# A change to a kernel

A Trainium2 kernel in raw Bass. Each change is traced through the code before it is run; then its result is given, and at the end why.

## The inputs

From the reference program:

~~~python
kernel_name = 'mk_adaln_ffn_d2_seqx_r4_2b4a86'
~~~

The reference program's inputs, by name, type and shape:

~~~text
x: float32 [2, 1024, 256]
fside_16xSxS_0: float32 [16, 1024, 1024]
cond_64: float32 [2, 64]
mask_BxS_bk0: bool [2, 1024]
L0_cond_g_in: float32 [256]
L0_cond_null_attn_bias: float32 [16]
L0_cond_Wq: float32 [256, 1024]
L0_cond_Wkv: float32 [256, 128]
L0_cond_Wo: float32 [1024, 256]
L0_cond_g_out: float32 [256]
L0_ffn_norm_weight: float32 [256]
L0_ffn_router_weight: float32 [16, 256]
L0_ffn_router_bias: float32 [16]
L0_ffn_fc1_weight: float32 [16, 1024, 256]
L0_ffn_fc1_bias: float32 [16, 1024]
L0_ffn_fc2_weight: float32 [16, 256, 1024]
L0_ffn_fc2_bias: float32 [16, 256]
L1_cond_wt: float32 [8, 256]
L1_cond_wg: float32 [8, 64]
L1_cond_w_gate: float32 [8, 256, 128]
L1_cond_w_up: float32 [8, 256, 128]
L1_cond_w_down: float32 [8, 128, 256]
L1_cond_sw_gate: float32 [256, 256]
L1_cond_sw_up: float32 [256, 256]
L1_cond_sw_down: float32 [256, 256]
L1_ffn_w_router: float32 [256, 8]
L1_ffn_w1: float32 [8, 256, 1024]
L1_ffn_b1: float32 [8, 1024]
L1_ffn_w2: float32 [8, 1024, 256]
L1_ffn_b2: float32 [8, 256]
~~~

## The kernel

This version passes the check below. Parts that the changes do not touch are left out, as marked.

~~~python
from contextlib import ExitStack
import concourse.bass as bass
from concourse import mybir
P = 128
F32 = mybir.dt.float32
I32 = mybir.dt.int32
U32 = mybir.dt.uint32
U8 = mybir.dt.uint8
F32R = mybir.dt.float32r
HIGH = -4096
ALU = mybir.AluOpType
ACT = mybir.ActivationFunctionType
AX = mybir.AxisListType.X
ds = bass.ds
B, N, D = 2, 1024, 256
KD = D // P
T = B * N // P
QT = N // P
H, DH = 16, 64
E0, F0 = 16, 1024
FC = F0 // P
# ... lines 22 to 34 left out
HIDE = -1e38
# ... lines 36 to 40 left out
def repeat(ap, n):
    return ap.unsqueeze(1).to_broadcast([ap.shape[0], n, ap.shape[1]])
def done(n):
    return n + 1
def moe_kernel(nc, x, bias, cond, condT, mask, g_in, null_bias, wq, wkv, wo, g_out, norm_w, rw, rb,
               w1, b1, w2, b2, wt, wg, wgate, wup, wdown, wr, v1, c1, v2, c2, out, upto="end"):
    with ExitStack() as ctx:
        def sem(name):
            return ctx.enter_context(nc.semaphore(name))
        def sb(name, shape, dt=F32, into=ctx):
            return into.enter_context(nc.sbuf_tensor(name, shape, dt))
# ... lines 52 to 56 left out
        acc0 = dram("acc0", (B * N, D + 1))
# ... lines 58 to 70 left out
        w_in = [sem(f"w_in{u}") for u in range(RING)]
        consts_done = sem("consts_done")
        x_in = sem("x_in")
# ... lines 74 to 76 left out
        def load_expert_at(eng, w1t, w2t, e, u):
            eng.dma_start(w1_sb[:, u], w1t[ds(e, 1)].rearrange("a (k p) f -> p (a k) f", p=P)).then_inc(w_in[u], 16)
            eng.dma_start(w2_sb[:, u], w2t[ds(e, 1)].rearrange("a (c p) d -> p (a c) d", p=P)).then_inc(w_in[u], 16)
        def held_here(pool, n):
            pool.tensor_tensor(held[:, n:n + 1], ones[:, 0:1], ones[:, 0:1], ALU.mult)
        def finish_moments(dve, link):
            ev, od = stats[:, :, 1], stats[:, :, 4]
            link(dve.tensor_tensor(mom[:, MEAN], ev, od, ALU.add))
            link(dve.tensor_tensor(mom[:, TMP], ev, od, ALU.subtract))
# ... lines 86 to 91 left out
        idx = sb("idx", [P, E0 + 2], U32, into=mid)
        gtab = sb("gtab", [P, E0 + 1], into=mid)
        lg_all = sb("lg", [P, T + 1, E0], into=mid)
        LT_all = sb("LT", [E0, B * N + P], into=mid)
        lg, LT = lg_all[:, 0:T], LT_all[:, 0:B * N]
        wq_in, wo_in = sem("wq_in"), sem("wo_in")
# ... lines 98 to 114 stand in the diff
        blockseq = sb("blockseq", [1, B, QT], into=att)
        anylive = sb("anylive", [1, B, QT], into=att)
        startf = sb("startf", [1, B], into=att)
        start = sb("start", [1, B], I32, into=att)
        zrow = sb("zrow", [P, D + 1], into=att)
        go_b = sb("go_b", [P, D], into=att)
# ... lines 121 to 154 stand in the diff
                pool.wait_ge(pool_step, 1)
                pool.affine_select(out=ident[:], in_=ident[:], compare_op=ALU.not_equal, fill=1.0, base=0,
                                   pattern=[[-1, P]], channel_multiplier=1).then_inc(consts_done, 1)
                pool.memset(ones[:], 1.0).then_inc(consts_done, 1)
                pool.memset(window[:], 0.0).then_inc(pool_step, 1)
                pool.wait_ge(pool_step, 2)
                pool.affine_select(out=window[:], in_=window[:], compare_op=ALU.is_ge, fill=HIDE, base=N - P,
                                   pattern=[[-1, 2 * N - P]], channel_multiplier=1).then_inc(pool_step, 1)
            @block.vector
            def _(dve):
                dve.wait_ge(mask_in, 16)
                dve.tensor_reduce(anylive[:], mask8[0:1, :].rearrange("p (b t k) -> p b t k", b=B, k=P),
                                  AX, ALU.max).then_inc(mask_step, 1)
                dve.wait_ge(mask_step, 1)
                dve.wait_ge(consts_done, 1)
                dve.tensor_tensor(anylive[:], anylive[:], blockseq[:], ALU.mult).then_inc(mask_step, 1)
                dve.wait_ge(mask_step, 2)
# ... lines 172 to 179 stand in the diff
            eng.reg_mov(nk, 0)
            with eng.Fori(0, B) as b:
                first = eng.value_load(start[0:1, ds(b, 1)], min_val=0, max_val=QT)
                with eng.If(first < QT):
                    with eng.Fori(first, QT) as qt:
                        if on_tile:
                            on_tile(b, qt, eng.snap(nq))
                        if on_keys:
                            with eng.Fori(first, qt + 1) as kt:
                                on_keys(b, qt, kt, eng.snap(nq), eng.snap(nk))
                                eng.reg_add(nk, nk, 1)
                        if after:
                            after(b, qt, eng.snap(nq), eng.snap(nk))
                        eng.reg_add(nq, nq, 1)
            return nq
        with ExitStack() as ph:
            xrow = sb("xrow", [P, D], into=ph)
# ... lines 197 to 204 stand in the diff
            sc = sb("sc", [P, H, P], into=ph)
            PT = sb("PT", [P, 2, 4, P], into=ph)
            O = sb("O", [P, H, DH], into=ph)
            OT = sb("OT", [P, FC, P], into=ph)
            qT = sb("qT", [P, FC, P], into=ph)
            kblk = sb("kblk", [P, P], into=ph)
            vblk = sb("vblk", [P, DH], into=ph)
            comb = sb("comb", [P, P], into=ph)
# ... lines 213 to 220 stand in the diff
            pS = ps("pS", [P, 4, 512], ph)
# ... lines 222 to 231 stand in the diff
            QSTEP = 4
            KSTEP = 20
            NEGATED = (5, 9, 13, 16)
            FSTEP = 24
            def by_bank(tile, g):
                if len(tile.shape) == 2:
                    return tile.rearrange("p (a i r) -> p a r i", a=2, r=2)[:, g // 2, g % 2]
                return tile.rearrange("p (a i r) k -> p a r i k", a=2, r=2)[:, g // 2, g % 2]
            def heads(g):
                return [8 * (g // 2) + g % 2 + 2 * i for i in range(4)]
            def keys_values_sp(sp):
# ... lines 243 to 248 stand in the diff
                    pool.tensor_copy(xnT[:, :, ds(b * N + qt * P, P)], xcol[:]).then_inc(xn_kept, 1)
                return live_tiles(pool, "pool_kv", tile)
            def keys_values_dve(dve):
                steps = [0]
                def link(ins):
# ... lines 254 to 259 stand in the diff
                    dve.bn_stats(stats[:, ds(t, 1)].rearrange("p a s -> p (a s)"),
                                 x_sb[:, ds(t, 1)].rearrange("p a d -> p (a d)")).then_inc(stats_done, 1)
                tiles = live_tiles(dve, "dve_stats", tile_stats)
                dve.wait_ge(stats_done, done(dve.snap(tiles)))
                finish_moments(dve, link)
# ... lines 265 to 281 stand in the diff
                act.wait_ge(nv2_turned, 1)
# ... lines 283 to 291 stand in the diff
                    for k in range(KD):
# ... lines 293 to 299 stand in the diff
                pe.wait_ge(consts_done, 3)
                pe.wait_ge(att_in, 16 * ATT_LOADS)
                pe.wait_ge(nv2_ready, 1)
                pe.transpose(pn[:, 0:P], nv2[:].rearrange("p a d -> p (a d)"), ident[:]).then_inc(nv2_turned, 1)
                pe.wait_ge(nv2_kept, 1)
                pe.wait_ge(wo_in, 16)
# ... lines 306 to 311 stand in the diff
                        ins = pe.transpose(pt[:, k * P:(k + 1) * P], xrow[:, k * P:(k + 1) * P], ident[:])
                    ins.then_inc(xn_t, 1)
                    pe.wait_ge(xn_col, 2 * n + 2)
                    pe.wait_ge(kv_kept, done(2 * n))
                    for k in range(KD):
# ... lines 317 to 323 stand in the diff
                @block.sync
                def _(sp):
                    for s in (bias_in, pv_done, bias_ready, row_out, k_step, k_done, q_done):
                        sp.sem_inc(s, 1)
                    keys_values_sp(sp)
                    sp.sem_inc(ot_done, 2)
                    for s in (o_ready, ot_ready, ot_high):
                        sp.sem_inc(s, 1)
                    sp.sem_inc(sc_ready, 5)
                    def keys(b, qt, kt, nq, nk):
                        sp.wait_ge(bias_in, done(nk * 16))
                        sp.wait_ge(sc_ready, done(nk * 4))
# ... lines 336 to 348 stand in the diff
                        pool.wait_ge(bias_ready, done(nk * 4))
# ... lines 350 to 356 stand in the diff
                            part = by_bank(bias_sb[:, ds(nk % 2, 1)].rearrange("p a h k -> p (a h) k"), g)
                            pool.tensor_tensor(part, part, repeat(comb[:], 4), ALU.add).then_inc(bias_ready, 1)
                    live_tiles(pool, "pool_att", None, keys)
                @block.tensor
                def _(pe):
                    def turn_row(n):
                        pe.wait_ge(f_step, n * FSTEP + FSTEP)
                        for k in range(KD):
                            ins = pe.transpose(pS[:, 0, k * P:(k + 1) * P], row[:, k * P:(k + 1) * P], ident[:])
# ... lines 366 to 380 left out
                                ins.then_inc(ot_done, 1)
                    def project(n):
                        pe.wait_ge(ot_ready, n + 1)
                        pe.wait_ge(ot_high, n + 1)
                        for c in range(FC):
# ... lines 386 to 409 stand in the diff
                            if h % 8 >= 6:
                                ins.then_inc(s_done, 1)
                        def turn(g):
                            pe.wait_ge(p_ready, nk * 16 + 4 * g + 4)
                            if g >= 2:
                                pe.wait_ge(pt_ready, nk * 4 + g - 1)
                            for i, h in enumerate(heads(g)):
                                ins = pe.transpose(pT[:, g % 2, i * P:(i + 1) * P], sc[:, h], ident[:])
                            ins.then_inc(t_done, 1)
                        def weigh(g):
                            pe.wait_ge(pt_ready, nk * 4 + g + 1)
                            for i, h in enumerate(heads(g)):
                                ins = pe.matmul(pO[:, h // 8, (h % 8) * DH:(h % 8 + 1) * DH], PT[:, g % 2, i], vblk[:],
# ... lines 423 to 429 left out
                    def after(b, qt, nq, nk):
                        pe.wait_ge(sc_ready, done(nk * 4 + 4))
# ... lines 432 to 436 left out
                    tiles = pe.snap(live_tiles(pe, "pe_att", queries, keys, after))
# ... lines 438 to 441 left out
                def _(act):
# ... lines 443 to 445 left out
                    def root(n, at):
                        act.wait_ge(f_step, n * FSTEP + at)
                        act.activation(mv[:, 6:7], mv[:, 5:6], ACT.Sqrt).then_inc(f_root, 1)
                    def columns(n):
                        act.wait_ge(row_turned, n + 1)
                        act.activation(col[:].rearrange("p k t -> p (k t)"), pS[:, 0, 0:D], ACT.Copy).then_inc(col_ready, 1)
                    def rows_out(n, to, rows):
                        act.wait_ge(f_step, n * FSTEP + FSTEP)
                        act.dma_start(to, rows).then_inc(row_out, 16)
                    def dead_rows_out(n):
                        with act.If(n < 1):
                            act.wait_ge(f_step, FSTEP)
                            act.dma_start(table[0:B * N, 0:D].rearrange("(t p) d -> p t d", p=P),
                                          repeat(row[:], T)).then_inc(dead_rows, 16)
                    def dead_logits(n):
                        with act.If(n < 1):
                            act.wait_ge(lt_kept, 1)
                            act.activation(lg[:], repeat(lg_all[:, T], T), ACT.Copy).then_inc(dead_kept, 1)
                            act.wait_ge(q_done, done(1))
# ... lines 465 to 475 stand in the diff
                        def exps(g):
                            act.wait_ge(k_step, done(nk * KSTEP + NEGATED[g]))
                            for h in heads(g):
                                act.activation(sc[:, h], sc[:, h], ACT.Exp, bias=st[:, NEG, h:h + 1],
                                               accum_out=st[:, RS, h:h + 1]).then_inc(p_ready, 1)
                        def keep(g):
                            act.wait_ge(t_done, nk * 4 + g + 1)
                            if g >= 2:
                                act.wait_ge(pv_done, done(nk * 4 + g - 1))
                            act.activation(PT[:, g % 2].rearrange("p h q -> p (h q)"), pT[:, g % 2], ACT.Copy).then_inc(pt_ready, 1)
# ... lines 486 to 489 left out
                        act.activation(st[:, ALPHA], st[:, DIF], ACT.Exp).then_inc(alpha_ready, 1)
                        keep(3)
                    def after(b, qt, nq, nk):
                        columns(nq)
                        act.wait_ge(ot_done, nq * 2 + 4)
                        act.activation(OT[:, FC // 2:FC].rearrange("p c q -> p (c q)"), pT[:, 1], ACT.Copy).then_inc(ot_high, 1)
                        dead_logits(nq)
                        rows_out(nq, table[ds(act.snap(last) * P, P), 0:D], row[:])
                        act.reg_mov(last, b * QT + qt)
                    tiles = act.snap(live_tiles(act, "act_att", queries, keys, after))
                    root(tiles, 9)
                    root(tiles, 22)
                    columns(tiles)
                    dead_rows_out(tiles)
                    dead_logits(tiles)
                    rows_out(tiles, table[ds(act.snap(last) * P, P), 0:D], row[:])
                    act.wait_ge(dead_rows, 16)
                    act.wait_ge(row_out, done(16 * (tiles + 1)))
# ... lines 508 to 514 stand in the diff
                        dve.tensor_tensor(mv[:, 1:2], st6[:, 1:2], st6[:, 4:5], ALU.add).then_inc(f_step, 1)
                        dve.tensor_tensor(mv[:, 2:3], st6[:, 1:2], st6[:, 4:5], ALU.subtract).then_inc(f_step, 1)
                        dve.tensor_tensor(mv[:, 4:5], st6[:, 2:3], st6[:, 5:6], ALU.add).then_inc(f_step, 1)
                        dve.wait_ge(f_step, at + 4)
                        dve.tensor_scalar(mv[:, 0:1], mv[:, 1:2], 0.5, None, ALU.mult).then_inc(f_step, 1)
                        dve.tensor_tensor(mv[:, 3:4], mv[:, 2:3], mv[:, 2:3], ALU.mult).then_inc(f_step, 1)
                        dve.tensor_scalar(mv[:, 5:6], mv[:, 4:5], 1.0 / D, EPS, ALU.mult, ALU.add).then_inc(f_step, 1)
                        dve.wait_ge(f_step, at + 7)
# ... lines 523 to 527 left out
                    def norms(n, heads_done):
                        at = n * FSTEP
                        dve.wait_ge(o_proj, heads_done)
                        dve.tensor_copy(yr[:], pO[:, 0, 0:D]).then_inc(f_step, 1)
                        dve.wait_ge(f_step, at + 1)
                        moments_of(at + 1, yr[:])
                        dve.scalar_tensor_tensor(mv[:, 5:6], mv[:, 3:4], 0.25, mv[:, 5:6], ALU.mult, ALU.add).then_inc(f_step, 1)
                        dve.wait_ge(f_root, n * 2 + 1)
                        dve.reciprocal(mv[:, 7:8], mv[:, 6:7]).then_inc(f_step, 1)
                        dve.wait_ge(f_step, at + 10)
                        dve.tensor_scalar(yr[:], yr[:], mv[:, 0:1], mv[:, 7:8], ALU.subtract, ALU.mult).then_inc(f_step, 1)
                        dve.wait_ge(f_step, at + 11)
                        dve.tensor_tensor(yr[:], yr[:], go_b[:], ALU.mult).then_inc(f_step, 1)
                        dve.wait_ge(f_step, at + 12)
                        moments_of(at + 12, yr[:])
                        dve.tensor_tensor(mv[:, 4:5], mv[:, 0:1], mv[:, 0:1], ALU.mult).then_inc(f_step, 1)
                        dve.scalar_tensor_tensor(mv[:, 5:6], mv[:, 3:4], 0.25, mv[:, 5:6], ALU.mult, ALU.add).then_inc(f_step, 1)
                        dve.wait_ge(f_step, at + 21)
                        dve.tensor_tensor(mv[:, 5:6], mv[:, 5:6], mv[:, 4:5], ALU.add).then_inc(f_step, 1)
                        dve.wait_ge(f_root, n * 2 + 2)
                        dve.reciprocal(mv[:, 7:8], mv[:, 6:7]).then_inc(f_step, 1)
                        dve.wait_ge(f_step, at + 23)
                        dve.wait_ge(row_out, done(n * 16))
                        dve.scalar_tensor_tensor(row[:], yr[:], mv[:, 7:8], nw_b[:], ALU.mult, ALU.mult).then_inc(f_step, 1)
                    def router(n):
                        dve.wait_ge(lg_done, n + 1)
                        dve.tensor_tensor(lgr[:], pS[:, 1, 0:E0], rb_b[:], ALU.add).then_inc(lg_row, 1)
                    def keep(n):
                        tile = dve.snap(last)
                        dve.wait_ge(lg_row, n + 1)
                        dve.tensor_scalar(lg_all[:, ds(tile, 1)].rearrange("p a e -> p (a e)"), lgr[:], 1.0, None,
                                          ALU.mult).then_inc(lt_kept, 1)
# ... lines 560 to 573 stand in the diff
                        dve.wait_ge(k_done, done(nk * 2))
                        dve.wait_ge(k_step, done(at))
                        mine = [[by_bank(st[:, n], g) for n in range(8)] for g in range(4)]
                        def put(step, ins):
                            ins.then_inc(k_step, 1)
                        def add(g):
                            dve.wait_ge(bias_ready, done(nk * 4 + g + 1))
                            dve.wait_ge(s_done, nk * 4 + g + 1)
                            dve.tensor_tensor(by_bank(sc[:], g), pS[:, g].rearrange("p (i k) -> p i k", k=P),
                                              by_bank(bias_sb[:, ds(nk % 2, 1)].rearrange("p a h k -> p (a h) k"), g),
                                              ALU.add).then_inc(sc_ready, 1)
                        def largest(g, step):
                            dve.wait_ge(sc_ready, done(nk * 4 + g + 5))
                            put(step, dve.tensor_reduce(mine[g][TMAX], by_bank(sc[:], g), AX, ALU.max))
                        def joined(g, step, wait):
                            dve.wait_ge(k_step, done(at + wait))
                            put(step, dve.tensor_tensor(mine[g][TMAX], mine[g][TMAX], mine[g][MAX], ALU.max))
                        def shifts(g, step, wait):
                            dve.wait_ge(k_step, done(at + wait))
# ... lines 593 to 610 left out
                        dve.wait_ge(k_step, done(at + 16))
                        put(17, dve.tensor_copy(st[:, MAX], st[:, TMAX]))
                        dve.wait_ge(alpha_ready, nk + 1)
                        put(18, dve.tensor_tensor(O[:], O[:], bcast(st[:, ALPHA], DH), ALU.mult))
                        put(19, dve.tensor_tensor(st[:, LEN], st[:, LEN], st[:, ALPHA], ALU.mult))
                        dve.wait_ge(k_step, done(at + 19))
                        put(20, dve.tensor_tensor(st[:, LEN], st[:, LEN], st[:, RS], ALU.add))
                        for half in range(2):
                            dve.wait_ge(pv_done, done(nk * 4 + 2 * half + 2))
                            mine = O[:, 8 * half:8 * half + 8].rearrange("p h d -> p (h d)")
                            dve.tensor_tensor(mine, mine, pO[:, half], ALU.add).then_inc(k_done, 1)
                    def after(b, qt, nq, nk):
                        dve.wait_ge(k_done, done(nk * 2))
                        dve.wait_ge(k_step, done(nk * KSTEP))
                        dve.reciprocal(st[:, RL], st[:, LEN]).then_inc(q_step, 1)
                        dve.wait_ge(q_step, nq * QSTEP + 4)
                        dve.tensor_tensor(O[:], O[:], bcast(st[:, RL], DH), ALU.mult).then_inc(o_ready, 1)
# ... lines 628 to 633 left out
                    tiles = dve.snap(live_tiles(dve, "dve_att", queries, keys, after))
# ... lines 635 to 641 left out
        with ExitStack() as picked:
            b1_sb = sb("b1_sb", [P, E0, FC], into=picked)
            b2_sb = sb("b2_sb", [P, E0, D], into=picked)
            with ExitStack() as ph:
# ... lines 646 to 662 left out
                earlier = sb("earlier", [P, P], into=ph)
# ... lines 664 to 667 left out
                pv = ps("c_pv", [P, 512], ph)
                pn = ps("c_pn", [P, 512], ph)
                soft, soft_exp, gates_out, step, e_in, chunk_in, lists_in, pe_step, c_step = [
                    sem(n) for n in ("soft", "soft_exp", "gates_out", "pick_step", "e_in", "chunk_in", "lists_in",
# ... lines 672 to 674 left out
                with nc.Block() as block:
                    @block.sync
                    def _(sp):
                        sp.dma_start(chunk[:, 0], LT[:].rearrange("e (c k) -> e c k", c=CPE)).then_inc(chunk_in, 16)
                        sp.dma_start(b1_sb[:], b1).then_inc(e_in, 16)
                        sp.dma_start(b2_sb[:].rearrange("p e d -> p (e d)"), b2.partition_broadcast(P)).then_inc(e_in, 16)
                        sp.wait_ge(soft, 5)
                        sp.dma_start(table[0:B * N, D:ROW].rearrange("(t p) e -> p t e", p=P), lg[:]).then_inc(gates_out, 16)
                        sp.wait_ge(step, SORTED)
                        sp.dma_start(lists[:], best[:]).then_inc(lists_in, 16)
                        sp.wait_ge(lists_in, 16)
                        sp.wait_ge(gates_out, 16)
                        sp.wait_ge(e_in, 32)
                    @block.gpsimd
                    def _(pool):
# ... lines 690 to 708 left out
                    def _(dve):
# ... lines 710 to 787 left out
                    def _(act):
                        act.wait_ge(soft, 2)
                        act.activation(lg[:], lg[:], ACT.Exp).then_inc(soft_exp, 1)
                    @block.tensor
                    def _(pe):
# ... lines 793 to 818 left out
            def expert_phase(tag, src, width, dst, out_width, gidx, sidx, gates, from_row, b1t, b2t, w1t, w2t,
                             experts, act_fn, counts):
                with ExitStack() as ph:
# ... lines 822 to 833 left out
                    def per_block(eng, name, body, begin=None):
# ... lines 835 to 841 left out
                        nblk, _ = counts
# ... lines 843 to 854 left out
                    with nc.Block() as block:
                        @block.sync
                        def _(sp):
                            for s in (fc2_done, y_read, yg_ready):
                                sp.sem_inc(s, 1)
                            with sp.Fori(0, experts // RING - 1) as r:
                                for u in range(RING):
                                    if counts is None:
                                        sp.wait_ge(fc2_done, done(RING * r + u + 1))
                                    else:
                                        end = sp.value_load(counts[1][0:1, ds(RING * r + u, 1)], min_val=0, max_val=BLK)
                                        sp.wait_ge(fc2_done, done(end))
                                    load_expert_at(sp, w1t, w2t, RING * r + u + RING, u)
                        @block.gpsimd
                        def _(pool):
# ... lines 870 to 897 left out
                        def _(pe):
# ... lines 899 to 922 left out
                        def _(act):
                            def body(j, e, u):
                                act.wait_ge(fc2_done, done(j))
                                for c in range(FC):
                                    if c % 4 == 0:
                                        act.wait_ge(fc1_done, j * 2 + c // 4 + 1)
                                    act.activation(hT[:, c], pH[:, c // 4, (c % 4) * P:(c % 4 + 1) * P], act_fn,
                                                   bias=b1t[:, ds(e, 1), c]).then_inc(gelu_done, 1)
                            per_block(act, "act", body)
                        @block.vector
                        def _(dve):
# ... lines 934 to 999 left out
        TC = CH // P
# ... lines 1001 to 1072 left out
        with ExitStack() as ph:
# ... lines 1074 to 1086 left out
            f_in, f_step, cond_done, cond_kept, f_exp = [
# ... lines 1088 to 1090 left out
            half = TC * (D + 1)
# ... lines 1092 to 1203 left out
            with nc.Block() as block:
                @block.sync
                def _(sp):
# ... lines 1207 to 1228 left out
                def _(pool):
                    pool.iota(rev[:], pattern=[[-1, E1]], base=E1, channel_multiplier=0,
                              allow_small_or_imprecise_dtypes=True).then_inc(late_const, 1)
                    pool.memset(W[:, :, 0:EG - E1], 1.0).then_inc(late_const, 1)
                    pool.memset(xc[:], 0.0).then_inc(acc_done, 1)
                    gated_pool(pool)
                @block.vector
                def _(dve):
# ... lines 1237 to 1299 left out
                def _(act):
                    act.wait_ge(cond_done, 1)
                    act.activation(cond_bias[:], pc[0:E1, 0:B], ACT.Copy).then_inc(cond_kept, 1)
                    act.wait_ge(cond_kept, 1)
                    def keep_high(c):
                        at = slice(CH * c, CH * c + CH)
                        act.wait_ge(route.low_ready, c + 1)
                        act.wait_ge(route.high_ready, c + 1)
                        act.activation(xparts[:, 0, :, at], x1T[:, :, at], ACT.Copy).then_inc(x_kept, 1)
                    act.wait_ge(cw_in[0], 48)
                    act.activation(cparts[:, 0, 0], cw[:, 0], ACT.Copy).then_inc(w_kept, 1)
                    route.scalar(act, lambda c: keep_high(c - 1) if c >= 1 else None)
                    keep_high(NCH - 1)
                    gated_scalar(act)
                    second.scalar(act)
                @block.tensor
                def _(pe):
                    pe.wait_ge(f_in, 64)
                    pe.matmul(pc[0:E1, 0:B], wg_sb[:], cT[:], start=True, stop=True).then_inc(cond_done, 1)
                    route.tensor(pe, lambda c: pe.wait_ge(route.row_ready, TC * c + TC), lambda: None, lambda: None)
                    gated_tensor(pe)
                    def sums_are(s):
                        pe.wait_ge(acc_done, done(s + 2))
                    second.tensor(pe, lambda c: sums_are(STEPS - NCH + c), lambda: sums_are(STEPS - 2),
                                  lambda: sums_are(STEPS - 1))
# ... lines 1325 to 1352 left out
        with ExitStack() as ph:
            before = sb("before", [P, P], into=ph)
# ... lines 1355 to 1376 left out
            with nc.Block() as block:
                @block.gpsimd
                def _(pool):
# ... lines 1380 to 1396 left out
                def _(dve):
# ... lines 1398 to 1450 left out
                def _(act):
                    act.wait_ge(h_step, 2)
                    act.activation(lg[:], lg[:], ACT.Exp).then_inc(h_exp, 1)
                    keep_high(act, 0)
                    for c in range(NCH):
                        for n in range(2):
                            act.wait_ge(b_ready, 2 * c + n + 1)
                            for t in range(TC * c, TC * c + TC):
                                ins = act.activation(Bv[:, t, n, 1], Bv[:, t, n, 2], ACT.Copy, scale=best2[:, n, t:t + 1])
                            ins.then_inc(g_ready, 1)
                @block.tensor
                def _(pe):
                    pe.wait_ge(h_const, 4)
                    pe.wait_ge(m_ready, 1)
                    pe.matmul(pP[:, 0:T * E1], before[:], M[:].rearrange("p t e -> p (t e)"), start=True, stop=True)
                    pe.matmul(pQ[:, 0:T * E1], ones[:], M[:].rearrange("p t e -> p (t e)"), start=True, stop=True).then_inc(counted, 1)
                    for t in range(T):
                        if t % TC == 0:
                            pe.wait_ge(a_ready, 2 * (t // TC) + 2)
                            pe.wait_ge(g_ready, 2 * (t // TC) + 2)
                        for n in range(2):
                            ins = pe.matmul(pM[0:SUB, 0:2 * COLS], A[:, t, n], Bv[:, t, n, 0:2].rearrange("p v c -> p (v c)"),
                                            start=(t == 0 and n == 0), stop=(t == T - 1 and n == 1))
                    ins.then_inc(a_used, 1)
        if upto == "route1":
            return
        with ExitStack() as ph:
# ... lines 1478 to 1506 left out
            with nc.Block() as block:
                @block.sync
                def _(sp):
                    sp.sem_inc(gelu_done, FC)
                    for s in (fc2_done, y_biased):
                        sp.sem_inc(s, 1)
                    for e in range(E1 - RING):
                        sp.wait_ge(w_lo, 2 * e + 2)
                        load_expert(sp, v1, v2, e + RING, e)
                @block.gpsimd
                def _(pool):
# ... lines 1518 to 1552 left out
                def _(pe):
# ... lines 1554 to 1599 left out
                def _(act):
                    def columns(j):
                        act.wait_ge(turned, j + 1)
                        act.activation(xh[:], pX[:, :, 0:WIDE], ACT.Copy).then_inc(xh_ready, 1)
                    columns(0)
                    def body(j, e, first):
                        for c in range(FC):
                            act.wait_ge(fc1_done, j * FC + c + 1)
                            act.activation(h[:, c], pH[:, c % 4, 0:WIDE], ACT.Gelu_apprx_tanh,
                                           bias=c1_sb[:, e, c:c + 1]).then_inc(gelu_done, 1)
                        columns(j + 1)
                        if first and e + 1 < E1:
                            act.wait_ge(fc2_done, j + 1)
                            keep_high(act, e + 1)
                    per_block(act, "act", body)
                @block.vector
                def _(dve):
# ... lines 1617 to 1682 left out
~~~

## The check

Each version is built for the chip and then run in the instruction-level simulator with its race detector on. The run must end, and the outputs must be finite and agree with the reference within bounds. A version can fail by a data race, a semaphore race, a deadlock, NaN or inf, wrong values, a read of memory that it has not written, or a refusal by the build. The simulator fills memory that was never written with NaN and refuses most reads of bytes that still belong to an earlier tile.

## Change 1, to the kernel above

~~~diff
--- before.py
+++ after.py
@@ -98,17 +98,16 @@
         att = ctx.enter_context(ExitStack())
         xnT = sb("xnT", [P, KD, B * N], into=att)
         kT = sb("kT", [P, B * N], into=att)
-        v_sb = sb("v_sb", [P, T, DH], into=att)
+        v_sb = sb("v_sb", [P, T, DH + H], into=att)
         hide = sb("hide", [P, B * N], into=att)
         window = sb("window", [P, 2 * N - P], into=att)
         wq_sb = sb("wq_sb", [P, KD, H * DH], into=att)
         wo_sb = sb("wo_sb", [P, FC, D], into=att)
         wk2 = sb("wk2", [P, KD, 2, DH], into=att)
-        wv = sb("wv", [P, KD, DH], into=att)
+        wv = sb("wv", [P, KD, DH + H], into=att)
         gcol = sb("gcol", [P, KD], into=att)
         mask8 = sb("mask8", [P, B * N], U8, into=att)
-        nkT = sb("nkT", [P, B], into=att)
-        nk2 = sb("nk2", [P, 2], into=att)
+        nk = sb("nk", [P, DH], into=att)
         nv = sb("nv", [P, DH], into=att)
         unseen = sb("unseen", [P, D], into=att)
         nullb = sb("nullb", [P, H], into=att)
@@ -121,34 +120,34 @@
         nw_b = sb("nw_b", [P, D], into=att)
         rw_sb = sb("rw_sb", [P, KD, E0], into=att)
         rb_b = sb("rb_b", [P, E0], into=att)
-        att_in, mask_in, moments, rooted, zeroed, acc0_zero, mask_step, pool_step = [
-            sem(n) for n in ("att_in", "mask_in", "moments", "rooted", "zeroed", "acc0_zero", "mask_step", "pool_step")]
-        ATT_LOADS = 12
+        att_in, norm_in, mask_in, moments, rooted, zeroed, acc0_zero, mask_step, pool_step, hide_ready = [
+            sem(n) for n in ("att_in", "norm_in", "mask_in", "moments", "rooted", "zeroed", "acc0_zero", "mask_step",
+                             "pool_step", "hide_ready")]
+        ATT_LOADS, NORM_LOADS = 6, 5
         with nc.Block() as block:
             @block.sync
             def _(sp):
                 sp.dma_start(mask8[:], mask.partition_broadcast(P)).then_inc(mask_in, 16)
                 sp.dma_start(x_sb[:], x.rearrange("b (t p) d -> p (b t) d", p=P)).then_inc(x_in, 16)
-                sp.dma_start(gcol[:], g_in).then_inc(att_in, 16)
+                sp.dma_start(wq_sb[:], wq.rearrange("(k p) n -> p k n", p=P)).then_inc(wq_in, 16)
+                sp.dma_start(wo_sb[:], wo.rearrange("(c p) d -> p c d", p=P)).then_inc(wo_in, 16)
+            @block.scalar
+            def _(act):
+                act.dma_start(nv[:], cond[1:2, :].partition_broadcast(P)).then_inc(att_in, 16)
+                act.dma_start(nk[:], cond[0:1, :].partition_broadcast(P)).then_inc(att_in, 16)
                 for half in range(2):
-                    sp.dma_start(wk2[:, :, half], wkv[:, 0:DH].rearrange("(k p) n -> p k n", p=P)).then_inc(att_in, 16)
-                    sp.dma_start(nkT[half * DH:(half + 1) * DH, :], condT).then_inc(att_in, 16)
-                sp.dma_start(wv[:], wkv[:, DH:2 * DH].rearrange("(k p) n -> p k n", p=P)).then_inc(att_in, 16)
-                sp.dma_start(nv[:], cond[1:2, :].partition_broadcast(P)).then_inc(att_in, 16)
-                sp.dma_start(nullb[:], null_bias.partition_broadcast(P)).then_inc(att_in, 16)
-                sp.dma_start(rw_sb[:], rw).then_inc(att_in, 16)
-                sp.dma_start(rb_b[:], rb.partition_broadcast(P)).then_inc(att_in, 16)
-                sp.dma_start(go_b[:], g_out.partition_broadcast(P)).then_inc(att_in, 16)
-                sp.dma_start(nw_b[:], norm_w.partition_broadcast(P)).then_inc(att_in, 16)
-                sp.dma_start(wo_sb[:], wo.rearrange("(c p) d -> p c d", p=P)).then_inc(wo_in, 16)
-                sp.dma_start(wq_sb[:], wq.rearrange("(k p) n -> p k n", p=P)).then_inc(wq_in, 16)
-                sp.wait_ge(zeroed, 1)
-                sp.dma_start(acc0.rearrange("(t p) d -> p t d", p=P), repeat(zrow[:], T)).then_inc(acc0_zero, 16)
+                    act.dma_start(wk2[:, :, half], wkv[:, 0:DH].rearrange("(k p) n -> p k n", p=P)).then_inc(att_in, 16)
+                act.dma_start(wv[:, :, 0:DH], wkv[:, DH:2 * DH].rearrange("(k p) n -> p k n", p=P)).then_inc(att_in, 16)
+                act.dma_start(gcol[:], g_in).then_inc(att_in, 16)
+                act.dma_start(go_b[:], g_out.partition_broadcast(P)).then_inc(norm_in, 16)
+                act.dma_start(nw_b[:], norm_w.partition_broadcast(P)).then_inc(norm_in, 16)
+                act.dma_start(nullb[:], null_bias.partition_broadcast(P)).then_inc(norm_in, 16)
+                act.dma_start(rw_sb[:], rw).then_inc(norm_in, 16)
+                act.dma_start(rb_b[:], rb.partition_broadcast(P)).then_inc(norm_in, 16)
             @block.gpsimd
             def _(pool):
                 pool.iota(blockseq[:], pattern=[[0, B], [1, QT]], base=-QT, channel_multiplier=0,
                           allow_small_or_imprecise_dtypes=True).then_inc(consts_done, 1)
-                pool.memset(nk2[:], 0.0)
                 pool.memset(stats[:], 0.0)
                 pool.memset(zrow[:], 0.0).then_inc(zeroed, 1)
                 pool.memset(ident[:], 0.0).then_inc(pool_step, 1)
@@ -172,8 +171,7 @@
                 dve.tensor_reduce(startf[:], anylive[:], AX, ALU.min).then_inc(mask_step, 1)
                 dve.wait_ge(mask_step, 3)
                 dve.tensor_scalar(start[:], startf[:], float(QT), None, ALU.add).then_inc(mask_step, 1)
-                dve.tensor_scalar(hide[:], mask8[:], 1.0, -HIDE, ALU.subtract, ALU.mult).then_inc(mask_step, 1)
-                dve.wait_ge(mask_step, 5)
+                dve.wait_ge(mask_step, 4)
         def live_tiles(eng, name, on_tile, on_keys=None, after=None):
             nq, nk = eng.alloc_register(name + "_nq"), eng.alloc_register(name + "_nk")
             eng.reg_mov(nq, 0)
@@ -197,8 +195,8 @@
             xcol = sb("xcol", [P, KD, P], into=ph)
             nv2 = sb("nv2", [P, 2, DH], into=ph)
             nv2T = sb("nv2T", [P, P], into=ph)
-            nv2_ready, nv2_turned, nv2_kept, unseen_done, unseen_kept, nk2_done = [
-                sem(n) for n in ("nv2_ready", "nv2_turned", "nv2_kept", "unseen_done", "unseen_kept", "nk2_done")]
+            nv2_ready, nv2_turned, nv2_kept, unseen_done, unseen_kept, wqn_mul, wqn_ready = [
+                sem(n) for n in ("nv2_ready", "nv2_turned", "nv2_kept", "unseen_done", "unseen_kept", "wqn_mul", "wqn_ready")]
             stats_done, xn_row, xn_t, xn_col, xn_kept, kv_done, kv_kept = [
                 sem(n) for n in ("stats_done", "xn_row", "xn_t", "xn_col", "xn_kept", "kv_done", "kv_kept")]
             bias_sb = sb("bias_sb", [P, 2, H, P], into=ph)
@@ -213,8 +211,7 @@
             st = sb("st", [P, 8, H], into=ph)
             MAX, LEN, TMAX, NEG, DIF, ALPHA, RS, RL = range(8)
             yr = sb("yr", [P, D], into=ph)
-            row = sb("row", [P, D], into=ph)
-            col = sb("col", [P, KD, P], into=ph)
+            row, col = xrow, xcol
             st6 = sb("st6", [P, 6], into=ph)
             mv = sb("mv", [P, 8], into=ph)
             lgr = sb("lgr", [P, E0], into=ph)
@@ -222,10 +219,10 @@
             pT = ps("pT", [P, 2, 512], ph)
             pO = ps("pO", [P, 2, 512], ph)
             pt, pk, pv, pn = [pS[:, n] for n in range(4)]
-            (q_proj, q_ready, null_done, q_step, bias_in, staged, comb_ready, bias_ready, s_done, sc_ready, k_step, p_ready,
+            (q_proj, q_ready, q_step, bias_in, staged, comb_ready, bias_ready, s_done, sc_ready, k_step, p_ready,
              alpha_ready, t_done, pt_ready, pv_done, k_done, o_ready, ot_done, ot_ready, o_proj, q_done, f_step, f_root,
              row_turned, col_ready, lg_done, lg_row, lt_done, lt_kept, row_out, ot_high, dead_kept, dead_rows) = [sem("t_" + n) for n in (
-                 "q_proj", "q_ready", "null_done", "q_step", "bias_in", "staged", "comb_ready", "bias_ready", "s_done",
+                 "q_proj", "q_ready", "q_step", "bias_in", "staged", "comb_ready", "bias_ready", "s_done",
                  "sc_ready", "k_step", "p_ready", "alpha_ready", "t_done", "pt_ready", "pv_done", "k_done", "o_ready",
                  "ot_done", "ot_ready", "o_proj", "q_done", "f_step", "f_root", "row_turned", "col_ready", "lg_done",
                  "lg_row", "lt_done", "lt_kept", "row_out", "ot_high", "dead_kept", "dead_rows")]
@@ -243,6 +240,11 @@
                 for s in (stats_done, xn_t, xn_kept, kv_kept):
                     sp.sem_inc(s, 1)
             def keys_values_pool(pool):
+                pool.wait_ge(wq_in, 16)
+                pool.wait_ge(att_in, 16 * ATT_LOADS)
+                pool.tensor_tensor(sc[:].rearrange("p h k -> p (h k)").rearrange("p (a d) -> p a d", d=DH),
+                                   wq_sb[:].rearrange("p k (h d) -> p (k h) d", d=DH), repeat(nk[:], KD * H),
+                                   ALU.mult).then_inc(wqn_mul, 1)
                 def tile(b, qt, n):
                     pool.wait_ge(xn_col, 2 * n + 2)
                     pool.tensor_tensor(held[:, 0:1], ones[:, 0:1], ones[:, 0:1], ALU.mult)
@@ -254,6 +256,7 @@
                     steps[0] += 1
                     ins.then_inc(moments, 1)
                     dve.wait_ge(moments, steps[0])
+                dve.tensor_scalar(hide[:], mask8[:], 1.0, -HIDE, ALU.subtract, ALU.mult).then_inc(hide_ready, 1)
                 dve.wait_ge(x_in, 16)
                 def tile_stats(b, qt, n):
                     t = b * QT + qt
@@ -265,17 +268,21 @@
                 link(dve.tensor_scalar(mom[:, TMP], mom[:, VAR], EPS, None, ALU.add))
                 dve.wait_ge(rooted, 1)
                 link(dve.reciprocal(mom[:, RSTD], mom[:, TMQ]))
+                dve.wait_ge(wqn_mul, 1)
+                dve.tensor_reduce(wv[:, :, DH:DH + H], sc[:].rearrange("p h k -> p (h k)").rearrange("p (a h d) -> p a h d", a=KD, d=DH),
+                                  AX, ALU.add).then_inc(wqn_ready, 1)
                 def tile(b, qt, n):
                     t = b * QT + qt
                     dve.wait_ge(xn_t, done(n))
                     dve.tensor_scalar(xrow[:], x_sb[:, ds(t, 1)].rearrange("p a d -> p (a d)"),
                                       mom[:, MEAN, ds(t, 1)], mom[:, RSTD, ds(t, 1)],
                                       ALU.subtract, ALU.mult).then_inc(xn_row, 1)
-                live_tiles(dve, "dve_kv", tile)
+                tiles = live_tiles(dve, "dve_kv", tile)
                 dve.wait_ge(unseen_done, 1)
-                dve.wait_ge(att_in, 16 * ATT_LOADS)
+                dve.wait_ge(norm_in, 16 * NORM_LOADS)
                 dve.tensor_copy(unseen[:], pn[:, 0:D]).then_inc(unseen_kept, 1)
                 dve.wait_ge(unseen_kept, 1)
+                return tiles
             def keys_values_act(act):
                 act.wait_ge(att_in, 16 * ATT_LOADS)
                 act.activation(nv2[:], repeat(nv[:], 2), ACT.Copy).then_inc(nv2_ready, 1)
@@ -283,9 +290,6 @@
                 act.activation(nv2T[:], pn[:, 0:P], ACT.Copy).then_inc(nv2_kept, 1)
                 act.wait_ge(moments, 8)
                 act.activation(mom[:, TMQ], mom[:, TMP], ACT.Sqrt).then_inc(rooted, 1)
-                for half in range(2):
-                    rows = slice(half * DH, (half + 1) * DH)
-                    act.activation(nk2[rows, half:half + 1], nkT[rows, 0:1], ACT.Copy).then_inc(nk2_done, 1)
                 def tile(b, qt, n):
                     act.wait_ge(xn_t, done(n + 1))
                     act.wait_ge(xn_kept, done(n))
@@ -293,7 +297,7 @@
                         act.activation(xcol[:, k], pt[:, k * P:(k + 1) * P], ACT.Copy, scale=gcol[:, k:k + 1]).then_inc(xn_col, 1)
                     act.wait_ge(kv_done, n + 1)
                     act.activation(kT[:, ds(b * N + qt * P, P)], pk[:, 0:P], ACT.Copy).then_inc(kv_kept, 1)
-                    act.activation(v_sb[:, ds(b * QT + qt, 1)].rearrange("p a d -> p (a d)"), pv[:, 0:DH],
+                    act.activation(v_sb[:, ds(b * QT + qt, 1)].rearrange("p a d -> p (a d)"), pv[:, 0:DH + H],
                                    ACT.Copy).then_inc(kv_kept, 1)
                 live_tiles(act, "act_kv", tile)
             def keys_values_pe(pe):
@@ -306,6 +310,7 @@
                 for c in range(FC):
                     ins = pe.matmul(pn[:, 0:D], nv2T[:], wo_sb[:, c], start=(c == 0), stop=(c == FC - 1))
                 ins.then_inc(unseen_done, 1)
+                pe.wait_ge(wqn_ready, 1)
                 def tile(b, qt, n):
                     pe.wait_ge(xn_row, n + 1)
                     for k in range(KD):
@@ -317,7 +322,7 @@
                         pe.matmul(pk[:, 0:P], wk2[:, k].rearrange("p a d -> p (a d)"), xcol[:, k],
                                   start=(k == 0), stop=(k == KD - 1))
                     for k in range(KD):
-                        ins = pe.matmul(pv[:, 0:DH], xcol[:, k], wv[:, k], start=(k == 0), stop=(k == KD - 1))
+                        ins = pe.matmul(pv[:, 0:DH + H], xcol[:, k], wv[:, k], start=(k == 0), stop=(k == KD - 1))
                     ins.then_inc(kv_done, 1)
                 return live_tiles(pe, "pe_kv", tile)
             with nc.Block() as block:
@@ -336,13 +341,16 @@
                         sp.dma_start(bias_sb[:, ds(nk % 2, 1)].rearrange("p a h k -> p (a h) k"),
                                      bias[:, ds(qt * P, P), ds(kt * P, P)].rearrange("h q k -> q h k")).then_inc(bias_in, 16)
                     live_tiles(sp, "sp_att", None, keys)
-                    sp.wait_ge(acc0_zero, 16)
+                    sp.wait_ge(zeroed, 1)
+                    sp.dma_start(acc0.rearrange("(t p) d -> p t d", p=P), repeat(zrow[:], T)).then_inc(acc0_zero, 16)
                     for u in range(RING):
                         load_expert(sp, w1, w2, u, u)
+                    sp.wait_ge(acc0_zero, 16)
                 @block.gpsimd
                 def _(pool):
                     tiles = pool.snap(keys_values_pool(pool))
                     pool.wait_ge(kv_kept, done(tiles * 2))
+                    pool.wait_ge(hide_ready, 1)
                     held_here(pool, 1)
                     def keys(b, qt, kt, nq, nk):
                         pool.wait_ge(pv_done, done(nk * 4))
@@ -350,7 +358,7 @@
                         pool.tensor_tensor(comb[:], window[:, ds((kt - qt + QT - 1) * P, P)],
                                            hide[:, ds(b * N + kt * P, P)], ALU.add).then_inc(comb_ready, 1)
                         pool.tensor_copy(kblk[:], kT[:, ds(b * N + kt * P, P)]).then_inc(staged, 1)
-                        pool.tensor_copy(vblk[:], v_sb[:, ds(b * QT + kt, 1)].rearrange("p a d -> p (a d)")).then_inc(staged, 1)
+                        pool.tensor_copy(vblk[:], v_sb[:, ds(b * QT + kt, 1), 0:DH].rearrange("p a d -> p (a d)")).then_inc(staged, 1)
                         pool.wait_ge(comb_ready, nk + 1)
                         pool.wait_ge(bias_in, done(nk * 16 + 16))
                         for g in range(4):
@@ -386,24 +394,24 @@
                             ins = pe.matmul(pO[:, 0, 0:D], OT[:, c], wo_sb[:, c], start=(c == 0), stop=(c == FC - 1))
                         ins.then_inc(o_proj, 1)
                     projected = pe.snap(keys_values_pe(pe))
-                    pe.wait_ge(nk2_done, 2)
                     pe.wait_ge(wq_in, 16)
+                    pe.wait_ge(norm_in, 16 * NORM_LOADS)
+                    pe.wait_ge(unseen_kept, 1)
                     def queries(b, qt, nq):
                         pe.wait_ge(xn_kept, done(projected))
+                        pe.wait_ge(kv_kept, done(projected * 2))
                         for c in range(FC):
                             for k in range(KD):
                                 ins = pe.matmul(pT[:, c // 4, (c % 4) * P:(c % 4 + 1) * P], wq_sb[:, k, c * P:(c + 1) * P],
                                                 xnT[:, k, ds(b * N + qt * P, P)], start=(k == 0), stop=(k == KD - 1))
-                        ins.then_inc(q_proj, 1)
-                        pe.wait_ge(q_ready, nq * 2 + 2)
-                        pe.wait_ge(f_step, nq * FSTEP + 1)
-                        for c in range(FC):
-                            ins = pe.matmul(pO[:, 0, 2 * c:2 * c + 2], qT[:, c], nk2[:], start=True, stop=True)
-                        ins.then_inc(null_done, 1)
+                            if c % 4 == 3:
+                                ins.then_inc(q_proj, 1)
                     def keys(b, qt, kt, nq, nk):
                         pe.wait_ge(q_done, done(nq))
                         pe.wait_ge(staged, nk * 2 + 2)
                         for h in range(H):
+                            if h % 8 == 0:
+                                pe.wait_ge(q_ready, nq * 2 + 1 + h // 8)
                             at = (h % 2) * DH
                             ins = pe.matmul(pS[:, 2 * (h // 8) + h % 2, (h % 8 // 2) * P:(h % 8 // 2 + 1) * P],
                                             qT[at:at + DH, h // 2], kblk[at:at + DH, :], start=True, stop=True)
@@ -465,11 +473,11 @@
                             act.activation(LT[:].rearrange("e (t p) -> e t p", p=P), repeat(LT_all[:, B * N:], T),
                                            ACT.Copy).then_inc(dead_kept, 1)
                     def queries(b, qt, nq):
-                        root(nq, 9)
-                        act.wait_ge(q_proj, nq + 1)
                         for g in range(2):
+                            act.wait_ge(q_proj, nq * 2 + g + 1)
                             act.activation(qT[:, 4 * g:4 * g + 4].rearrange("p c q -> p (c q)"), pT[:, g], ACT.Copy,
                                            scale=DH ** -0.5).then_inc(q_ready, 1)
+                        root(nq, 9)
                         root(nq, 22)
                         dead_rows_out(nq)
                     def keys(b, qt, kt, nq, nk):
@@ -508,7 +516,7 @@
                     act.activation(held[:, 0:1], ones[:, 0:1], ACT.Copy)
                 @block.vector
                 def _(dve):
-                    keys_values_dve(dve)
+                    tiles = dve.snap(keys_values_dve(dve))
                     def moments_of(at, rows):
                         dve.bn_stats(st6[:], rows).then_inc(f_step, 1)
                         dve.wait_ge(f_step, at + 1)
@@ -560,14 +568,15 @@
                         dve.wait_ge(lt_done, n + 1)
                         dve.tensor_scalar(LT_all[:, ds(tile * P, P)], pS[0:E0, 2, 0:P], 1.0, None,
                                           ALU.mult).then_inc(q_done, 1)
+                    dve.wait_ge(kv_kept, done(tiles * 2))
                     dve.tensor_copy(pO[:, 0, 0:D], unseen[:]).then_inc(o_proj, 1)
                     def queries(b, qt, nq):
                         dve.wait_ge(ot_done, nq * 2 + 2)
                         dve.memset(st[:, LEN], 1.0).then_inc(q_step, 1)
                         dve.tensor_copy(O[:], repeat(nv[:], H)).then_inc(q_step, 1)
                         norms(nq, nq + 1)
-                        dve.wait_ge(null_done, nq + 1)
-                        dve.tensor_tensor(st[:, MAX], pO[:, 0, 0:H], nullb[:], ALU.add).then_inc(q_step, 1)
+                        dve.scalar_tensor_tensor(st[:, MAX], v_sb[:, ds(b * QT + qt, 1), DH:DH + H].rearrange("p a h -> p (a h)"),
+                                                 DH ** -0.5, nullb[:], ALU.mult, ALU.add).then_inc(q_step, 1)
                     def keys(b, qt, kt, nq, nk):
                         at = nk * KSTEP
                         dve.wait_ge(q_step, nq * QSTEP + 3)
~~~

### Trace

**Step 1. The diff in order.**
- Tiles: `v_sb` [P,T,80], `wv` [P,KD,80]; `nk` [P,64] replaces `nkT`, `nk2`.
- Semaphores and first block: `norm_in` and `hide_ready` are new. Small loads move to the scalar queue, split 6 and 5. `acc0` zeroing leaves this block.
- DVE start: the `hide` build moves out, and the final wait becomes `mask_step` 4.
- KV phase: `wqn_mul`, `wqn_ready`; `row, col = xrow, xcol`; `null_done` goes.
- Pool multiplies `wq_sb` by `nk` into `sc`. DVE reduces it into `wv[:, :, DH:DH+H]` and builds `hide`.
- The `pv` matmul and its evacuation take 80 columns; PE waits `wqn_ready`.
- Attention: sp zeroes `acc0` late; pool waits `hide_ready`; `vblk` takes 64 of 80 columns.
- PE `queries` signals `q_proj` twice; the null matmuls and two waits go; `keys` waits `q_ready` by half.
- ACT copies q before `root(nq, 9)`. DVE forms `st[:, MAX]` from `v_sb` and `nullb`.

**Step 2. Load counts.** `att_in` receives nv, nk, two wk2, wv and gcol: 6, matching `ATT_LOADS` and 96. `norm_in` receives go_b, nw_b, nullb, rw_sb, rb_b: 5, giving 80. Every printed wait takes the full total, so partial DMA completion, which the Trainium skill's DMA page warns about, cannot satisfy it. Readers: `gcol` and `nv` in ACT follow `att_in`. `nv` in DVE's O seed follows the `kv_kept` chain, which contains ACT's wait. `wk2` and `wv` in PE follow `att_in`. `go_b`, `nw_b`, `nullb`, `rb_b` in DVE follow `norm_in`, and `rw_sb` in PE follows `pe.wait_ge(norm_in, 16 * NORM_LOADS)`.

**Step 3. Is the product shaped and placed correctly?** `sc` holds 16*128 = 2048 floats; viewed with d=64 it is [P,32,64]. `wq_sb` as `p (k h) d` has k step 1024 = 16*64, so it merges into [P,32,64]; `repeat(nk[:], 32)` agrees. The reduce views `sc` as a=2, h=16, d=64 and yields [P,2,16], the shape of `wv[:, :, 64:80]`. The pool op waits `wq_in` 16 and `att_in` 96; the reduce waits `wqn_mul`; PE waits `wqn_ready` before its first tile. All 80 columns of `wv` are written before they are read.

**Step 4. Is the value the same?** Previously score = (DH**-0.5 * q_h)·k_null, with k_null in column 0 of `condT`. Now `xcol`·(wq_h·cond[0]) is scaled by DH**-0.5 and `nullb` is added. `xnT` is a copy of `xcol`, gain included, so the inputs agree. Tokens sit on partitions in `pv`, as `st[:, MAX]` wants. Only rounding order differs, on the reading that `condT` is the transpose of `cond`, whose row 1 already supplies nv.

**Step 5. `hide` moved.** DVE writes it with `.then_inc(hide_ready, 1)` in the second block; `mask8` was awaited through `mask_in` in the first. The printed reader, pool's `comb` add, follows `pool.wait_ge(hide_ready, 1)`. In the first block the counts are anylive 1, product 2, startf 3, start 4, so `mask_step` 4 covers `start`.

**Step 6. Aliased `row` and `col`.** Could `norms(0)` overwrite `xrow` while PE still transposes the last KV tile? DVE first waits `kv_kept, done(tiles * 2)`. ACT's increments follow `kv_done`, which PE raises after the transposes. Could `columns(0)` overwrite `xcol` under the last pool copy? ACT never waits for that last `xn_kept`, but it waits `row_turned`, raised by PE, whose `queries` passed `xn_kept, done(projected)` earlier. With zero live tiles neither KV access exists.

**Step 7. Removed waits in PE `queries`.** Gone are `q_ready` 2nq+2, `f_step` nq*24+1, and DVE's `null_done`.
- pO: `project` writes pO bank 0 and DVE copies it to `yr`. The next PE write is `weigh(0)`, after `pt_ready`, from `keep`, after `t_done`, after `turn`, after `p_ready`, after ACT's `k_step` wait. DVE raises those steps after its `f_step, at + 1` wait in `norms`. The chain holds for nq = 0, 1 and the last.
- pS bank 3: DVE copies `unseen` from `pn`, and head scores write that bank. `pe.wait_ge(unseen_kept, 1)` orders them.
- pS banks 1 and 2: ACT's last `pk`, `pv` reads are covered by the new `kv_kept` wait in `queries`.
- pT: ACT reads bank 0 after `q_proj` 2nq+1 while PE fills bank 1 for c = 4..7, so the banks are disjoint. `turn(0)` comes after h = 8 has waited `q_ready` 2nq+2, so both reads are finished.

**Step 8. `q_ready` by halves.** Heads 0..7 read `qT` chunks 0..3, written by the copy g=0 (value 2nq+1). Heads 8..15 read chunks 4..7 (value 2nq+2). For nq=0: 1 and 2; nq=3: 7 and 8. ACT's rewrite of `qT` waits a later `q_proj`, and PE matmuls complete in program order.

**Step 9. Can ACT's new order block?** ACT waits `q_proj` first; PE's projection for nq needs only KV sums and its previous `project`, which depend on ACT's and DVE's earlier `after`. Then `root(nq, 9)` follows DVE, which needs `o_proj` nq+1, already raised by DVE's seed or `project`. No cycle appears. Exact placement of `project` and `turn_row` in PE is in omitted lines, which the diff leaves alone.

**Step 10. `st[:, MAX]` and `sc` reuse.** The v_sb read follows DVE's `kv_kept` wait. Earlier MAX accesses are DVE's own, closed by `k_step, done(nk * KSTEP)` in `after`. `q_step` still counts three per `queries` plus the reciprocal, 4 = QSTEP. The first score add to `sc` follows the reduce through `wqn_ready`, PE, `kv_done` and `kv_kept`.

**Step 11. Builder questions.** `v_sb[:, ds(...,1), DH:DH+H].rearrange("p a h -> p (a h)")` merges a size-one axis of step 80 with 16 elements. The merged axis is well defined as 16 unit steps; whether the builder insists on matching steps is not shown. The same applies to `vblk`. SBUF: v_sb +1024 B, wv +128 B, row and col −2048 B, so usage falls. Four semaphores arrive and two leave.

**Step 12. `acc0`.** sp waits `zeroed` 1, sends the DMA while `zrow` is still in scope, and waits `acc0_zero` 16 before its stream in the block ends. Later users stand beyond it.

**Step 13. Weighing.** No printed access lacks an ordering. The riskiest is pO and pS reuse after the null matmuls left; it is closed by the `k_step` to `pt_ready` chain and by `pe.wait_ge(unseen_kept, 1)`. The remaining doubt is the size-one merge and the omitted PE lines. The forecast is a pass.

Verdict before the run: it passes the check (chance of passing: 82 in 100).

### Result

The version passed the check. It also gave the right result on a Trainium2 chip.

## Why change 1 passed

A near version failed with a data race:

~~~text
PsumBankConflict: PSUM bank conflict (core 0): PE WRITE(pS) and the earlier DVE READ(pS) both use PSUM bank 3, partitions 0-31, and nothing orders them: the earlier instruction is DVE instruction #22 and engine PE is only synchronized with DVE instructions through #21.
Prior Instruction I-1164 : DVE TensorCopy wait:S[norm_in]>=80 out=[dt.float32@unseen_set:[[256, 128], [1, 256]]] in=[dt.float32@pS_set+1536:[[2048, 128], [1, 256]]]  update:S[unseen_kept]++1
[cut]
~~~

From that version to this one:

~~~diff
--- before.py
+++ after.py
@@ -397,6 +397,8 @@
                     pe.wait_ge(wq_in, 16)
                     pe.wait_ge(norm_in, 16 * NORM_LOADS)
+                    pe.wait_ge(unseen_kept, 1)
                     def queries(b, qt, nq):
                         pe.wait_ge(xn_kept, done(projected))
+                        pe.wait_ge(kv_kept, done(projected * 2))
                         for c in range(FC):
                             for k in range(KD):
~~~

The place that could most easily have broken is PSUM bank 3. DVE reads it with `dve.tensor_copy(unseen[:], pn[:, 0:D])`. In `keys`, PE later writes the scores of odd heads from 9 up into `pS[:, 3]`.

The old `queries` waited `f_step, nq * FSTEP + 1`. DVE raises that value only after its own `dve.wait_ge(unseen_kept, 1)`, so PE was ordered behind the copy. The change deletes that wait together with the null matmuls. The first trip's other PE waits do not replace it:
- `norm_in` counts loads.
- `staged` comes from Pool and `q_ready` from ACT, and neither engine has by then waited for anything that DVE raises at or after the copy.
- `q_done` starts with an increment from sp.

`pe.wait_ge(unseen_kept, 1)` restores the edge.

The near version lacks it, and its message names a PE write of `pS` against the DVE copy that updates `unseen_kept`, bank 3, with PE synchronized only through DVE #21. The write is likely one of those score matmuls. The near version also lacks the `kv_kept` wait in `queries`, but that counts ACT copies, which wait for nothing that DVE raises at or after its read, so it cannot order that read; adding it alone is not run.

The deciding rule comes from the message and the PSUM page: two engines on one bank and quadrant need ordering. The other removed orderings are closed by the `k_step` to `pt_ready` chain for `pO`, by `q_ready` for `qT` and `pT`, and by `kv_kept` for `pS` banks 1 and 2.

The trace in hindsight. The forecast was right. Step 7 decided it: it listed the waits removed with the null matmuls, found that `unseen` is copied from bank 3, and quoted `pe.wait_ge(unseen_kept, 1)`.

The recount gives 6 and 5 loads (96 and 80), 4 for `mask_step`, and 4 for QSTEP. Step 11's list omits `nk` against `nkT` and `nk2` (256 - 16 = +240 bytes); the net is -656, so usage still falls.

Steps 6 and 9 rest partly on left-out PE lines that place `turn_row` and `project`. Step 4 assumes the layout of `cond`. The result settles the size-one merge in step 11 and the agreement of values within the bounds.

To carry over. When a block of matmuls is removed together with its waits, check which earlier reads of other PSUM banks by another engine those waits also ordered, and find a remaining wait before the next write that covers each such read, directly or by a chain through another engine.
